# A change to a kernel

A Trainium2 kernel in raw Bass. Each change is traced through the code before it is run; then its result is given, and at the end why.

## The inputs

From the reference program:

~~~python
kernel_name = 'mk_conv_attn_hybrid_d4_conv_nchw128_0f295e'
~~~

The reference program's inputs, by name, type and shape:

~~~text
x: float32 [16, 128, 28, 28]
L0_conv_W: float32 [128, 128, 3, 3]
L1_conv_w1: float32 [128, 128, 3, 3]
L1_conv_w2: float32 [128, 128, 3, 3]
L1_conv_gamma1: float32 [128]
L1_conv_beta1: float32 [128]
L1_conv_mean1: float32 [128]
L1_conv_var1: float32 [128]
L1_conv_gamma2: float32 [128]
L1_conv_beta2: float32 [128]
L1_conv_mean2: float32 [128]
L1_conv_var2: float32 [128]
L2_attn_W: float32 [128, 128]
L2_attn_v: float32 [128]
L2_ffn_router_w: float32 [128, 8]
L2_ffn_router_b: float32 [8]
L2_ffn_expert_w: float32 [8, 128, 128]
L2_ffn_expert_b: float32 [8, 128]
L3_attn_W: float32 [384, 128]
L3_attn_b: float32 [384]
L3_ffn_sigma: float32 [16]
L3_ffn_phi: float32 [4096, 16]
L3_ffn_M_u: float32 [4, 3, 128, 128]
L3_ffn_M_phi_plus: float32 [4, 16, 128, 128]
L3_ffn_M_phi_minus: float32 [4, 16, 128, 128]
L3_ffn_log_weights: float32 [4]
L3_ffn_gumbel: float32 [4]
~~~

## The kernel

This version passes the check below. Parts that the changes do not touch are left out, as marked.

~~~python
from contextlib import ExitStack
import numpy as np
import concourse.bass as bass
from concourse import mybir
F32 = mybir.dt.float32
BF16 = mybir.dt.bfloat16
ALU = mybir.AluOpType
ACT = mybir.ActivationFunctionType
AX = mybir.AxisListType
RMAX = bass.bass_isa.ReduceOp.max
C = 128; HW = 28; T = HW * HW; PW = HW + 2; HALF = T // 2; ROWS = HW // 2
TAPS = 9; RING = 4; ROUND = 1.5 * 2.0 ** 23; LEVELS = 15.0
# ... lines 13 to 16 left out
def conv_layers(nc, ai, x1, NP):
    with ExitStack() as ctx:
# ... lines 19 to 30 left out
        xin = sb("xin", [128, 2, T])
        xn = sb("xn", [128, 2, PW, PW])
        rows3 = sb("rows3", [128, 2, PW, HW]); box = sb("box", [128, 2, HW, HW])
        ring = sb("ring", [128, RING, 4, 2 * T])
        stats = sb("stats", [128, 2, 2, 6]); mv = sb("mv", [128, 2, 2]); gmv = sb("gmv", [128, 2, 2]); pad = sb("pad", [128, 2])
        dev = sb("dev", [128, 2]); dev2 = sb("dev2", [128, 2]); gvar = sb("gvar", [128, 2]); gstd = sb("gstd", [128, 2]); grstd = sb("grstd", [128, 2])
        act1 = sb("act1", [128, 4, HALF]); actq = sb("actq", [128, 4, HALF]); xq = sb("xq", [128, 2, PW, PW], BF16)
        tmp = sb("tmp", [128, 4, HALF]); xout = sb("xout", [128, 2, T])
# ... lines 39 to 49 left out
        def _(sp):
            sp.dma_start(w0[:, :, :], ai["w0t"]).then_inc(s_ld, 16)
            sp.dma_start(w0_rows[:, :], ai["w0r"]).then_inc(s_st, 16)
            sp.dma_start(wq1[:, :, :], ai["w1t"]).then_inc(s_ld, 16)
            sp.dma_start(wq2[:, :, :], ai["w2t"]).then_inc(s_ld, 16)
            for n, k in enumerate(["gamma1", "gamma2", "beta1", "beta2", "mean1", "mean2", "var1", "var2"]):
                sp.dma_start(bn[:, n:n + 1], ai[k].rearrange("(c o) -> c o", o=1)).then_inc(s_ld, 16)
            sp.dma_start(xin[:, :, :], ai["x"][0:1].rearrange("a i c t -> c (a i) t")).then_inc(s_x, 16)
            with sp.Fori(0, NP - 1) as p:
                sp.wait_ge(s_x1, p + 1)
                sp.dma_start(xin[:, :, :], ai["x"][bass.ds(p + 1, 1)].rearrange("a i c t -> c (a i) t")).then_inc(s_x, 16)
                sp.wait_ge(s_o, 4 * p + 4)
                sp.dma_start(x1[bass.ds(p, 1)].rearrange("a i c t -> c (a i) t"), xout[:, :, :]).then_inc(s_st, 16)
            sp.wait_ge(s_o, 4 * NP)
            sp.dma_start(x1[NP - 1:NP].rearrange("a i c t -> c (a i) t"), xout[:, :, :]).then_inc(s_st, 16)
            sp.wait_ge(s_st, 16 * NP + 16)
# ... lines 66 to 95 left out
        def _(pe):
            pe.wait_ge(s_pool, 9)
            pe.matmul(psg[:, 0:4], group_avg[:, :], minus_half[:, 0:4], start=True, stop=True).then_inc(s_free, RING)
            with pe.Fori(0, NP) as p:
# ... lines 100 to 104 left out
                for ch in range(4):
                    pe.matmul(acc[:, ch, 0:HALF], zero_bf[:, 0:128], zero_bf[:, 128:128 + HALF], start=True, stop=False, skip_group_check=True)
                with pe.Fori(0, 3) as dy:
                    with pe.Fori(0, 3) as dx:
                        j = 9 * p + 3 * dy + dx
                        vec = act = 0
                        for r in range(32):
# ... lines 112 to 114 left out
                            for ch in range(4):
                                for g in range(4):
                                    mm = pe.matmul(acc[32 * g:32 * g + 32, ch, 0:HALF], onehot[:, 31 - r:63 - r], ring[:, r % RING, g, ch * HALF:(ch + 1) * HALF],
                                                   start=False, stop=False, skip_group_check=True)
# ... lines 119 to 121 left out
                for ch in range(4):
                    mm = pe.matmul(acc[:, ch, 0:HALF], minus_half[:, :], bx[:, ch * HALF:(ch + 1) * HALF], start=False, stop=True, skip_group_check=True)
                mm.then_inc(s_acc, 1)
                pe.wait_ge(s_x1, p + 1)
                for im in range(2):
                    for h in range(2):
                        for t in KEPT_TAPS:
                            y, x = t // 3, t % 3
                            mm = pe.matmul(acc[:, 2 * im + h, 0:HALF], wq1[:, t, :], xn[:, im, y + ROWS * h:y + ROWS * (h + 1), x:x + HW],
                                           start=(t == KEPT_TAPS[0]), stop=(t == KEPT_TAPS[-1]))
                        mm.then_inc(s_c1, 1)
                for im in range(2):
                    pe.wait_ge(s_q, 4 * p + 2 * im + 2)
                    for h in range(2):
                        for t in KEPT_TAPS:
                            y, x = t // 3, t % 3
                            mm = pe.matmul(acc[:, 2 * im + h, 0:HALF], wq2b[:, t, :], xq[:, im, y + ROWS * h:y + ROWS * (h + 1), x:x + HW],
# ... lines 139 to 141 left out
        def _(act):
# ... lines 143 to 145 left out
            act.activation(w0_neg[:, :, :], w0[:, :, :], ACT.Copy, scale=-1.0).then_inc(s_wact, 1)
# ... lines 147 to 149 left out
            with act.Fori(0, NP) as p:
# ... lines 151 to 161 left out
                for c in range(4):
                    act.wait_ge(s_c1, 4 * p + c + 1)
                    act.activation(act1[:, c, :], acc[:, c, 0:HALF], ACT.Relu, scale=bn_q[:, 0:1], bias=bn_shift[:, 0:1]).then_inc(s_a1, 1)
        @block.vector
        def _(dve):
# ... lines 167 to 197 left out
            with dve.Fori(0, NP) as p:
# ... lines 199 to 204 left out
                for im in range(2):
                    for h in range(2):
                        link(dve.bn_stats(stats[:, im, h, :], xin[:, im, h * HALF:(h + 1) * HALF]))
# ... lines 208 to 234 left out
                link(dve.tensor_scalar(tmp[:, :, :], acc[:, :, 0:HALF], -2.0, w0_sum[:, 0:1], ALU.mult, ALU.subtract))
# ... lines 236 to 246 left out
                for c in range(4):
                    im, h = c // 2, c % 2
                    dve.wait_ge(s_c2, 4 * p + c + 1)
                    ins = dve.scalar_tensor_tensor(out=tmp[:, c, :].rearrange("c (h w) -> c h w", w=HW), in0=acc[:, c, 0:HALF].rearrange("c (h w) -> c h w", w=HW), scalar=bn_q[:, 1:2],
# ... lines 251 to 258 left out
                    dve.tensor_scalar(xout[:, im, h * HALF:(h + 1) * HALF], tmp[:, c, :], 1.0 / LEVELS, None, ALU.mult).then_inc(s_o, 1)
# ... lines 260 to 266 left out
NK = 16
SEG = [(196, 392), (98, 196), (49, 98), (0, 49)]
HALVES = [((196, 392), [0]), ((0, 196), [1, 2, 3])]
QUART = HALF // 2
ORDER = [0, 4, 1, 3, 2, 5, 6]
POS = {blk: pos for pos, blk in enumerate(ORDER)}
STEPS = {0: 32, 4: 16, 1: 32, 3: 16, 2: 32, 5: 7}
PER_STEP = {0: 1, 4: 2, 1: 1, 3: 2, 2: 1, 5: 5}
START = {blk: sum(STEPS[o] for o in ORDER[:POS[blk]]) for blk in ORDER}
# ... lines 276 to 283 stand in the diff
    n = 2 if wd > 512 else 1
    return wd, n, wd // n
def buffer_of(blk):
    return 0 if width(blk)[1] == 2 else 1
def step_rows(blk, k):
    r0 = PER_STEP[blk] * k
    return list(range(r0, min(r0 + PER_STEP[blk], 32)))
SLOTS = [(blk, k) for blk in ORDER[:6] for k in range(STEPS[blk])]
assert len(SLOTS) == NS and NS % RINGS == 0
SLOT = max(4 * PER_STEP[blk] * width(blk)[0] for blk in ORDER[:6])
SUMS = []
for _blk, _k in SLOTS:
    SUMS.append((SUMS[-1] if SUMS else 0) + (4 * len(step_rows(_blk, _k)) if _blk < 5 else 1))
LEAD_DVE = RINGS - 1
LEAD_ACT = 3
USES = ["fill2", "fill3", "pt2a", "pt2b", "out2", "fill4", "pt3a", "pt3b", "out3", "fill5", "pt4a", "pt4b", "out4", "pt5a", "pt5b", "out5", "pt6a", "pt6b", "out6",
        "fill0a", "fill0b", "pt0a", "pt0b", "out0", "fill1a", "fill1b", "pt1a", "pt1b", "out1",
        "x0", "x1", "t0", "t1", "w0", "w1"]
USE = {name: j + 1 for j, name in enumerate(USES)}
OLD_USES = USE["out6"]; NEXT_USES = 6
AT_EVAC = 1
AT_OLD = {2: dict(fill=0, rowmax=1, exp=2, scale=3, pt=4, out=8), 3: dict(fill=2, rowmax=3, exp=4, scale=5, pt=12, out=16),
          4: dict(fill=10, rowmax=11, exp=12, scale=13, pt=20, out=24), 5: dict(fill=18, rowmax=19, exp=20, scale=21, pt=26, out=30), 6: dict(pt=32, out=36)}
AT_NEW = {0: dict(fill=38, rowmax=41, exp=42, scale=43, pt=44, out=48), 1: dict(fill=82, rowmax=85, exp=86, scale=87, pt=88, out=92)}
LN_AT = dict(stats=0, aggr=1, norm=3, turn=4, evac=5)
# ... lines 309 to 316 stand in the diff
    mixd = nc.dram_tensor("mix_scratch", (2 * NK, 128, 4, 128), F32, kind="Internal").ap()
    with ExitStack() as ctx:
        sb = lambda n, s, d=F32: ctx.enter_context(nc.sbuf_tensor("t_" + n, s, d))
# ... lines 320 to 326 stand in the diff
        wa = sb("wa", [128, 128]); rw = sb("rw", [128, 8]); rb = sb("rb", [128, 8]); eb = sb("eb", [8, 128]); lower = sb("lower", [128, 8, 8])
        wqkv = sb("wqkv", [128, 384]); bqk = sb("bqk", [128, 2]); bv = sb("bv", [128, 128])
        ew = sb("ew", [128, 1024]); half7 = sb("half7", [128, NT])
        sg = sb("sg", [128, 16]); lw = sb("lw", [128, 12]); sm8 = sb("sm8", [128, 12]); coef = sb("coef", [128, 4, 16])
        tok2 = sb("tok", [128, 2, NT, 128]); nrm2 = sb("nrm", [128, 2, NT, 128]); tokA = sb("tok_after", [128, NT, 128])
        proj2 = sb("proj", [128, 2, TP]); nrmT = sb("nrmT", [128, TP]); nrmU = sb("nrmU", [128, 2 + 1024])
        stats = sb("stats", [128, NT, 6]); mv = sb("mv", [128, NT, 2]); var = sb("var", [128, NT]); rstd = sb("rstd", [128, NT])
        small = sb("small", [128, 64]); pad = sb("pad", [128, 8]); corner = sb("corner", [128, TAIL * TAIL])
        S = sb("S", [128, NT, TP]); ring = sb("ring", [128, RINGS, SLOT]); PT = sb("PT", [128, NT, 128])
        ATw = sum(T - 128 * i for i in range(NT)); ATp = ATw + TP - T
        DW = T + TP + NT * 129 + ATp
        side = sb("side", [128, DW])
        def carver(t, size):
            off = [0]
            def carve(shape, parts=128):
                n = int(np.prod(shape)); a = t[0:parts, off[0]:off[0] + n]; off[0] += n
                assert off[0] <= size
                if len(shape) == 1: return a
                names = "abcd"[:len(shape)]
# ... lines 346 to 352 stand in the diff
        carve = carver(side, DW)
        mm_ = carve([NK, 128]); mdif = carve([NK, 128]); mu = carve([3, 128])
        carve = carver(side, DW)
        logit = carve([NT, 8]); prob = carve([NT, 8]); gt = carve([NT, 8, 8]); eq = carve([NT, 8, 8]); gateT = carve([TP], 8)
        carve = carver(side, DW)
        qT = carve([T]); kT = carve([TP]); vaug = carve([NT, 129]); AT = carve([ATp])
        assert NT * 144 + TP <= 2 * T + NT * 129 + TP - T
        zq, zmin = AT[:, 0:T], AT[:, T:2 * T]
        nrmA = AT[:, 0:TP].rearrange("p (t c) -> p t c", c=128)
        ATo = [sum(T - 128 * k for k in range(i)) for i in range(NT)]
        psS = pb("psS", [128, 2, 2, 512]); psF = pb("psF", [128, 512]); psC = pb("psC", [128, 512]); psB = pb("psB", [128, 1024])
        psZ = psS[:, 1, 1, 0:HALF].rearrange("p (a t) -> p a t", a=2)
        class Ev:
            def __init__(self, name, k): self.s = sem(name); self.k = k
# ... lines 367 to 370 left out
        x_in = Ev("x_in", 16)
        lnv = Ev("ln_var", 3); lns = Ev("ln_rstd", 3); lnB = Ev("ln_out", 3); pBT = Ev("ln_turned", 3); eBT = Ev("ln_channels", 3)
        lnv0 = Ev("ln0_var", 1); lns0 = Ev("ln0_rstd", 1); lnB0 = Ev("ln0_out", 1); tok_in = Ev("tokens_ready", 2)
        sums = Ev("sums", SUMS[-1]); th = Ev("tanhs", NS); csum = Ev("corner_sum", 1); cth = Ev("corner_tanh", 1); pK = Ev("corner_scored", 1)
        Sev = Ev("scores_out", 7); mx = Ev("row_max", 7); ex = Ev("exps", 7); eP = Ev("probs", 7)
        pL = Ev("logits", 1); sub8 = Ev("logits_less_max", 1); exp8 = Ev("logits_exp", 1); gate = Ev("gates", 1); pGT = Ev("gates_turned", 1); eGT = Ev("gates_turned_out", 1)
        pEB = Ev("expert_bias", 1); eEB = Ev("expert_bias_added", 1); pY = Ev("expert_out", 14); eY = Ev("expert_added", 14)
        pQ = Ev("qk_made", 2); zm = Ev("qk_min", 2); zexp = Ev("qk_exp", 2); qk = Ev("qk", 2); pV = Ev("v_made", 1); eV = Ev("v", 1)
# ... lines 379 to 385 stand in the diff
            v = ev.k * b + k
            if not isinstance(v, int) or v > 0:
                e.wait_ge(ev.s, v)
        def use(name, b):
            j = USE[name]
            if isinstance(b, int) and b == -1: return j - USE["out1"]
            if isinstance(b, int) and b == NI: return len(USES) * b + j - OLD_USES
            return len(USES) * b + j - (OLD_USES - NEXT_USES)
        def in_step(slot, due, tracks):
            for n, track in enumerate(tracks):
                while due[n] is not None and due[n] <= slot:
                    due[n] = next(track, None)
        def passes(e, prologue, one_pass, last):
            prologue()
            for b in range(3): one_pass(b, b % 2)
            trips = (NI - 4) // 2
# ... lines 402 to 404 left out
            one_pass(NI - 1, 1)
            last()
        no = lambda b, value: isinstance(b, int) and b == value
        def run(tracks, body):
            due = [next(track, None) for track in tracks]
            in_step(-1, due, tracks)
            body(lambda slot: in_step(slot, due, tracks))
            in_step(999, due, tracks)
        def alone(step):
# ... lines 414 to 416 left out
        def _(sp):
            for dst, src in ((wa[:, :], ai["wa"]), (rw[:, :], ai["rw"]), (eb[:, :], ai["eb"]), (wqkv[:, :], ai["wqkv"]), (ew[:, :], ai["ew"]),
                             (rb[:, :], ai["rb"].partition_broadcast(128)), (bv[:, :], ai["bqkv"][256:384].partition_broadcast(128)),
                             (bqk[:, 0:1], ai["bqkv"][0:128].rearrange("(c o) -> c o", o=1)), (bqk[:, 1:2], ai["bqkv"][128:256].rearrange("(c o) -> c o", o=1)),
                             (vcol[:, :], ai["v"].rearrange("(c o) -> c o", o=1)),
                             (sg[:, :], ai["sigma"].partition_broadcast(128)), (lw[:, 0:4], ai["lw"].partition_broadcast(128)), (lw[:, 4:8], ai["gum"].partition_broadcast(128))):
                sp.dma_start(dst, src).then_inc(s_ld, 16)
            def load_x(b, p):
                W(sp, sums, 1, b - 1)
                sp.dma_start(proj2[:, p, 0:T], x1[bass.ds(b, 1)].rearrange("a c t -> c (a t)")).then_inc(x_in.s, 16)
            def mix_setup():
                for i in range(4):
                    if i:
                        sp.wait_ge(s_brf, i)
                    sp.dma_start(mp, ai["mp"][i].rearrange("k d e -> d k e")).then_inc(s_br, 16)
                    sp.dma_start(mm_, ai["mm"][i].rearrange("k d e -> d k e")).then_inc(s_br, 16)
                    sp.dma_start(mu, ai["mu"][i].rearrange("k d e -> d k e")).then_inc(s_br, 16)
                    sp.wait_ge(s_mrun, i + 1)
                    sp.dma_start(mixd[:, :, i, :].rearrange("n d e -> d n e"), mrun.rearrange("p a b c -> p (a b) c")).then_inc(s_mst, 16)
                sp.wait_ge(s_mst, 64)
            def store(d):
# ... lines 438 to 452 stand in the diff
                if not no(b, 0) and not no(b, 1): load_mix(b - 2)
            def prologue():
                sp.wait_ge(s_pc, 10)
                load_x(0, 0)
            def last():
                load_mix(NI - 2)
                load_mix(NI - 1)
                store(NI - 1)
            passes(sp, prologue, one_pass, last)
            W(sp, stored, 0, NI)
        @block.gpsimd
        def _(pool):
            pool.memset(ident[:, :], 0.0).then_inc(s_pc, 1)
# ... lines 466 to 469 left out
            pool.memset(proj2[:, :, T:TP], 0.0).then_inc(s_pc, 1)
            pool.memset(side[:, :], 0.0).then_inc(s_pc, 1)
            pool.memset(S[:, :, T:TP], 0.0).then_inc(s_pc, 1)
            pool.memset(S[:, 6, 768:T], 0.0).then_inc(s_pc, 1)
            pool.memset(nrmU[:, :], 0.0).then_inc(s_pc, 1)
            pool.wait_ge(s_pc, 10)
            pool.affine_select(out=ident[:, :], in_=ident[:, :], compare_op=ALU.not_equal, fill=1.0, base=0, pattern=[[-1, 128]], channel_multiplier=1).then_inc(s_pc, 1)
# ... lines 477 to 483 left out
            def one_pass(b, p, bb=None):
                if not no(b, 0):
                    for k in range(3): root(lnv, lns, k + 1, b - 1)
                if not no(b, NI - 1): root(lnv0, lns0, 1, b + 1)
            def last():
                for k in range(3): root(lnv, lns, k + 1, NI - 1)
            passes(pool, lambda: root(lnv0, lns0, 1, 0), one_pass, last)
        @block.tensor
        def _(pe):
# ... lines 493 to 497 left out
            def transposes(src_of, dst_of, sem, ns=tiles):
                for t in ns:
                    ins = pe.transpose(dst_of(t), src_of(t), ident[0:src_of(t).shape[0], 0:src_of(t).shape[0]])
                ins.then_inc(sem, 1)
            def next_image(b, p, i):
                tok, nrm, proj = tok2[:, p], nrm2[:, p], proj2[:, p]
# ... lines 504 to 514 left out
                for h in range(2):
                    yield AT_NEXT["w"] + 2 * h
                    bank(f"w{h}", b)
                    pe.matmul(psF[:, 0:HALF], wa[:, :], proj[:, HALF * h:HALF * (h + 1)], start=True, stop=True).then_inc(s_fmade, 1)
# ... lines 519 to 530 left out
            def soft_old(blk, b, d, nrm):
                at = AT_OLD[blk]
                if blk < 6:
                    yield at["fill"]
                    W(pe, Sev, POS[blk] + 1, d)
                    fill(f"fill{blk}", blk, b, range(blk + 1, NT))
                yield at["pt"]
                W(pe, eP, blk + 1, d)
                turn_probs(f"pt{blk}a", blk, b, range(0, 4))
                yield at["pt"] + 2
                turn_probs(f"pt{blk}b", blk, b, range(4, 7))
                yield at["out"]
                attend(f"out{blk}", blk, b, nrm)
# ... lines 544 to 557 left out
            def after(d):
                def ln(L):
                    W(pe, lnB, L + 1, d)
                    transposes(lambda t: nrmA[:, t, :], lambda t: psB[:, 128 * t:128 * t + 128], pBT.s)
# ... lines 562 to 565 left out
                W(pe, eBT, 1, d)
                for t in tiles:
                    ins = pe.matmul(psB[:, 8 * t:8 + 8 * t], nrmT[:, 128 * t:128 * t + 128], rw[:, :], start=True, stop=True)
# ... lines 569 to 571 left out
                transposes(lambda t: prob[:, t, :], lambda t: psB[0:8, 128 * t:128 * t + 128], pGT.s)
                yield AT_MOE["bias"]
                W(pe, eGT, 1, d)
                for t in tiles:
                    ins = pe.matmul(psB[:, 128 * t:128 * t + 128], gateT[:, 128 * t:128 * t + 128], eb[:, :], start=True, stop=True)
                ins.then_inc(pEB.s, 1)
                for i in range(14):
# ... lines 579 to 582 left out
                    pe.matmul(psB[:, 512 * h:512 * h + 512], nrmT[:, 128 * t:128 * t + 128], ew[:, 512 * h:512 * h + 512], start=True, stop=True).then_inc(pY.s, 1)
                yield AT_LN[1] + LN_AT["turn"]
                ln(1)
                for a, at in ((0, AT_LIN["q"]), (1, AT_LIN["k"])):
                    yield at
                    if a == 0: W(pe, eBT, 2, d)
                    else: W(pe, zm, 1, d)
                    for h in range(2):
                        ins = pe.matmul(psB[:, 512 * h:512 * h + HALF], wqkv[:, 128 * a:128 * a + 128], nrmT[:, HALF * h:HALF * (h + 1)], start=True, stop=True)
# ... lines 592 to 594 left out
                for t in tiles:
                    ins = pe.matmul(psB[:, 128 * t:128 * t + 128], nrmT[:, 128 * t:128 * t + 128], wqkv[:, 256:384], start=True, stop=True)
                ins.then_inc(pV.s, 1)
                for i in tiles:
                    yield AT_LIN["a"] + 2 * i
                    wd = T - 128 * i
# ... lines 601 to 604 left out
                    for c0 in range(0, wd, 512):
                        c1 = min(wd, c0 + 512)
                        ins = pe.matmul(psB[:, o + c0:o + c1], kT[:, 128 * i:128 * i + 128], qT[:, 128 * i + c0:128 * i + c1], start=True, stop=True)
                    ins.then_inc(pAT.s, 1)
                for t in tiles:
                    yield AT_LIN["n"] + t
                    if t == 0: W(pe, eAT, 7, d)
                    if t >= 2: W(pe, eN, t - 1, d)
                    for i in range(t + 1):
                        ins = pe.matmul(psB[:, 512 * (t % 2):512 * (t % 2) + 129], AT[:, ATo[i] + 128 * (t - i):ATo[i] + 128 * (t - i) + 128], vaug[:, i, :], start=(i == 0), stop=(i == t))
# ... lines 615 to 629 stand in the diff
                def autoregressive(half):
                    (t0, t1), branches = HALVES[half]
                    W(pe, out_ready, half, d)
                    for j in range(3):
                        for s in branches:
                            lo, hi = SEG[s]
# ... lines 636 to 672 stand in the diff
                    part(*args)
            def one_pass(b, p, bb=None):
                tracks = []
                if not no(b, 0):
# ... lines 677 to 684 stand in the diff
                        if k == 0: W(pe, Sev, (-2, 0)[pos] if pos < 2 else pos - 1, b)
                        wd, nch, w = width(blk)
                        rows = step_rows(blk, k)
                        W(pe, th, st + 1, b)
                        for n, r in enumerate(rows):
                            for h in range(nch):
                                for q in range(4):
                                    g0 = (q * len(rows) + n) * wd if blk == 5 else (4 * n + q) * wd
                                    ins = pe.matmul(psS[32 * q:32 * q + 32, buf, h, 0:w], vhot[:, 31 - r:63 - r], ring[:, st % RINGS, g0 + h * w:g0 + h * w + w],
                                                    start=(r == 0), stop=(r == 31), skip_group_check=True)
                        ins.then_inc(s_credit, 1)
                        step(st)
                    W(pe, cth, 1, b)
                    for r in range(TAIL):
                        ins = pe.matmul(psS[0:32, 1, 0, CORNER_AT:CORNER_AT + TAIL], vhot[:, 31 - r:63 - r], corner[:, TAIL * r:TAIL * (r + 1)], start=(r == 0), stop=(r == TAIL - 1), skip_group_check=True)
# ... lines 700 to 707 stand in the diff
            act.wait_ge(s_set, 2)
            act.activation(sm8[:, 4:8], sm8[:, 0:4], ACT.Exp).then_inc(s_setp, 1)
            act.activation(sg[:, :], sg[:, :], ACT.Sqrt).then_inc(s_setp, 1)
            act.wait_ge(s_setp, 2)
            act.activation(sg[:, :], sg[:, :], ACT.Sqrt).then_inc(s_setp, 1)
            def next_image(b, p):
                proj = proj2[:, p]
                for h, (lo, hi) in enumerate(((0, 512), (512, T))):
                    yield AT_NEXT["tev"] + 2 * h
                    act.wait_ge(s_fmade, use(f"t{h}", b))
                    act.activation(proj[:, lo:hi], psF[:, 0:hi - lo], ACT.Copy).then_inc(s_fread, 1)
                for h in range(2):
                    yield AT_NEXT["wev"] + 2 * h
                    act.wait_ge(s_fmade, use(f"w{h}", b))
                    act.activation(proj[:, HALF * h:HALF * (h + 1)], psF[:, 0:HALF], ACT.Copy).then_inc(s_fread, 1)
            def soft(blk, d, at):
                yield at["exp"]
                R = TOK_ROWS[blk]
                W(act, mx, blk + 1, d)
                act.activation(S[0:R, blk, 0:T], S[0:R, blk, 0:T], ACT.Exp, bias=small[0:R, blk:blk + 1], accum_out=small[0:R, 8 + blk:9 + blk]).then_inc(ex.s, 1)
            def after(d):
                def ln(L):
                    W(act, pBT, L + 1, d)
                    if L < 2: act.activation(nrmT[:, :], psB[:, 0:TP], ACT.Copy).then_inc(eBT.s, 1)
                    else: act.activation(nrmU[:, 2:2 + T], psB[:, 0:T], ACT.Copy).then_inc(eBT.s, 1)
                yield AT_LN[0] + LN_AT["evac"]
                ln(0)
                yield AT_MOE["exp"]
                W(act, sub8, 1, d)
                act.activation(prob[:, :, :], logit[:, :, :], ACT.Exp).then_inc(exp8.s, 1)
                yield AT_MOE["evac"]
                W(act, pGT, 1, d)
                act.activation(gateT[:, :], psB[0:8, 0:TP], ACT.Copy).then_inc(eGT.s, 1)
                yield AT_LN[1] + LN_AT["evac"]
                ln(1)
                for a, at in ((0, AT_LIN["eq"]), (1, AT_LIN["ek"])):
                    yield at
                    W(act, zm, a + 1, d)
# ... lines 746 to 755 stand in the diff
                    act.activation(res, psB[:, 0:T], ACT.Copy).then_inc(eR.s, 1)
                for u in range(4 * NK):
                    at = AT_STU["conv"] + 2 * u + 1
                    if at - 2 < AT_STU["resev"] <= at:
                        yield AT_STU["resev"]
# ... lines 761 to 774 stand in the diff
                        n = 4 * len(step_rows(blk, k)) * width(blk)[0]
                        W(act, sums, SUMS[st], b)
                        act.activation(ring[:, st % RINGS, 0:n], ring[:, st % RINGS, 0:n], ACT.Tanh).then_inc(th.s, 1)
                        step(st - LEAD_ACT)
                    W(act, csum, 1, b)
# ... lines 780 to 786 stand in the diff
        def _(dve):
            class Chain:
                n = 0; turn = None
                def do(self, ins): self.n += 1; ins.then_inc(dch, 1)
                def sync(self): dve.wait_ge(dch, self.n if self.turn is None else token_layers.K * self.turn + self.n)
                def link(self, ins): self.do(ins); self.sync()
            c = Chain()
            dve.wait_ge(s_pc, 14)
            dve.wait_ge(s_ld, 16 * 13)
# ... lines 796 to 815 left out
            def mix_setup():
                for i in range(4):
# ... lines 818 to 831 left out
                    for k in range(NK):
                        if k % 2 == 0: yield at + 1 + k // 2
                        for eo, m in enumerate((msum, mdif)):
                            dst = mrun.rearrange("p a b c -> p (a b) c")[:, NK * eo + k, :]
# ... lines 836 to 842 left out
            def evac(blk, b):
# ... lines 844 to 847 left out
                dve.tensor_copy(S[0:R, blk, 128 * blk:T].rearrange("p (h w) -> p h w", h=nch), psS[0:R, buffer_of(blk), 0:nch, o:o + w]).then_inc(Sev.s, 1)
# ... lines 849 to 855 left out
            def filled(name, blk, b, lo, hi):
                dve.wait_ge(s_fmade, use(name, b))
                dve.tensor_copy(S[:, lo:hi, 128 * blk:128 * blk + 128], psF[:, 0:128 * (hi - lo)].rearrange("p (t c) -> p t c", c=128)).then_inc(s_fread, 1)
            def rowmax(blk, b, d, name):
# ... lines 860 to 862 left out
                dve.tensor_reduce(small[0:R, blk:blk + 1], S[0:R, blk, 0:T], AX.X, ALU.max, negate=True).then_inc(mx.s, 1)
            def scale(blk, d):
# ... lines 865 to 867 left out
                dve.tensor_scalar(S[0:R, blk, 0:T], S[0:R, blk, 0:T], small[0:R, 16 + blk:17 + blk], None, ALU.mult).then_inc(eP.s, 1)
            def turned(name, blk, b, lo, hi):
                R = TOK_ROWS[blk]
                dve.wait_ge(s_fmade, use(name, b))
                dve.tensor_copy(PT[:, lo:hi, 0:R], psF[:, 0:128 * (hi - lo)].rearrange("p (t c) -> p t c", c=128)[:, :, 0:R]).then_inc(s_fread, 1)
# ... lines 873 to 876 left out
            def soft_old(blk, b, d, tok):
                at = AT_OLD[blk]
                if blk < 6:
                    yield at["rowmax"]
                    filled(f"fill{blk}", blk, b, blk + 1, NT)
                    rowmax(blk, b, d, f"fill{blk}")
                    if blk == 5: rowmax(6, b, d, "fill5")
                    yield at["scale"]
                    scale(blk, d)
                    if blk == 5: scale(6, d)
                yield at["pt"] + 1
                turned(f"pt{blk}a", blk, b, 0, 4)
                yield at["pt"] + 3
                turned(f"pt{blk}b", blk, b, 4, 7)
                yield at["out"] + 1
                add_attended(f"out{blk}", blk, b, tok)
# ... lines 893 to 925 left out
            def next_image(b, p, i):
                tok, nrm = tok2[:, p], nrm2[:, p]
# ... lines 928 to 937 left out
            def after(d, b, p):
# ... lines 939 to 946 left out
                pl = psB[:, 0:56].rearrange("p (t e) -> p t e", e=8)
# ... lines 948 to 972 left out
                dve.tensor_tensor(tokA[:, :, :], tok[:, :, :], psB[:, 0:TP].rearrange("p (t c) -> p t c", c=128), ALU.add).then_inc(eEB.s, 1)
                W(dve, gate, 1, d)
                W(dve, eEB, 1, d)
                for i in range(14):
# ... lines 977 to 981 left out
                    for e in range(4):
                        ins = dve.scalar_tensor_tensor(out=tokA[0:R, t, :], in0=psB[0:R, 512 * h + 128 * e:512 * h + 128 * e + 128], scalar=prob[0:R, t, 4 * h + e:4 * h + e + 1], in1=tokA[0:R, t, :], op0=ALU.mult, op1=ALU.add)
# ... lines 984 to 990 left out
                for a, at_z, at_out in ((0, AT_LIN["zq"], AT_LIN["qout"]), (1, AT_LIN["zk"], AT_LIN["kout"])):
                    yield at_z
                    W(dve, pQ, a + 1, d)
                    c.link(dve.tensor_scalar(v2(zq), psB[:, :].rearrange("p (h w) -> p h w", h=2)[:, :, 0:HALF], bqk[:, a:a + 1], None, ALU.add))
# ... lines 995 to 997 left out
                    dve.scalar_tensor_tensor(out=(qT, kT[:, 0:T])[a], in0=zq, scalar=0.0, in1=zmin, op0=ALU.max, op1=ALU.add).then_inc(qk.s, 1)
# ... lines 999 to 1001 left out
                c.do(dve.tensor_tensor(vaug[:, :, 0:128], psB[:, 0:TP].rearrange("p (t c) -> p t c", c=128), bv[:, :].unsqueeze(1).to_broadcast([128, NT, 128]), ALU.add))
                c.sync()
                dve.memset(vaug[:, :, 128:129], 1.0).then_inc(eV.s, 1)
                for i in tiles:
                    yield AT_LIN["a"] + 2 * i + 1
                    wd = T - 128 * i; R = TOK_ROWS[i]
                    W(dve, pAT, i + 1, d)
                    o = 0 if wd > 512 else 512 * (i % 2)
                    ins = dve.tensor_tensor(AT[:, ATo[i]:ATo[i] + R], psB[:, o:o + R], causal[:, 0:R], ALU.mult)
                    if wd > R:
                        c.link(ins)
                        ins = dve.tensor_copy(AT[:, ATo[i] + R:ATo[i] + wd], psB[:, o + R:o + wd])
                    ins.then_inc(eAT.s, 1)
                for t in tiles:
# ... lines 1016 to 1018 left out
                    c.link(dve.tensor_scalar(small[0:R, 48 + t:49 + t], psB[0:R, o + 128:o + 129], 1e-6, None, ALU.add))
                    c.link(dve.reciprocal(small[0:R, 48 + t:49 + t], small[0:R, 48 + t:49 + t]))
                    dve.scalar_tensor_tensor(out=tokA[0:R, t, :], in0=psB[0:R, o:o + 128], scalar=small[0:R, 48 + t:49 + t], in1=tokA[0:R, t, :], op0=ALU.mult, op1=ALU.add).then_inc(eN.s, 1)
# ... lines 1022 to 1025 left out
            def spectral_out(d, half):
                yield AT_STU["out"][half]
                t0, t1 = HALVES[half][0]
                W(dve, eR, 1, d)
                W(dve, pZ, 2 * NK * (half + 1), d)
                r2 = res[:, 2 * t0:2 * t1].rearrange("p (t a) -> p a t", a=2)
                dve.tensor_tensor(r2, r2, psZ, ALU.add).then_inc(out_ready.s, 1)
            seen = {}
            def one_pass(b, p, bb=None):
                if bb is not None and c.turn is None: c.turn = bb; seen["at"] = c.n
                if bb is None and c.turn is not None:
                    K = c.n - seen["at"]
                    assert K == token_layers.K, K
                    c.turn = None; c.n = seen["at"] + K * ((NI - 4) // 2)
                proj = proj2[:, p]
                tracks = [evacs(b)]
                if not no(b, 0):
                    tracks += [last_evacs(b - 1)] + [soft_old(blk, b, b - 1, tok2[:, 1 - p]) for blk in range(2, 7)]
                tracks += [soft_new(blk, b, tok2[:, p]) for blk in range(2)]
                if not no(b, NI - 1): tracks.append(next_image(b, 1 - p, b + 1))
                if not no(b, 0): tracks.append(after(b - 1, b, 1 - p))
                if not no(b, 0) and not no(b, 1):
                    if not no(b, 2): tracks.append(spectral_out(b - 3, 1))
                    tracks.append(spectral_out(b - 2, 0))
                if no(b, 0): tracks.append(mix_setup())
                def body(step):
                    dve.wait_ge(s_fread, use("w1", b - 1))
                    for st, (blk, k) in enumerate(SLOTS):
                        rows = step_rows(blk, k); wd = T - 128 * blk
                        v = NS * b + st + 1 - RINGS
                        if not isinstance(v, int) or v > 0: dve.wait_ge(s_credit, v)
                        if blk < 5:
                            for n, r in enumerate(rows):
                                for q in range(4):
                                    i = 128 * blk + 32 * q + r; g = 4 * n + q
                                    dve.tensor_scalar(ring[:, st % RINGS, g * wd:(g + 1) * wd], proj[:, 128 * blk:T], proj[:, i:i + 1], None, ALU.add).then_inc(sums.s, 1)
                        else:
                            R = len(rows)
                            mine = proj[:, 128 * blk:128 * blk + 128].rearrange("p (q r) -> p q r", r=32)[:, :, rows[0]:rows[0] + R]
                            dve.tensor_tensor(ring[:, st % RINGS, 0:4 * R * wd].rearrange("p (q r w) -> p q r w", q=4, w=wd),
                                              proj[:, 128 * blk:T].unsqueeze(1).unsqueeze(1).to_broadcast([128, 4, R, wd]),
                                              mine.unsqueeze(3).to_broadcast([128, 4, R, wd]), ALU.add).then_inc(sums.s, 1)
                        step(st - LEAD_DVE)
                    pj = proj[:, T - TAIL:T]
                    dve.tensor_tensor(corner[:, :].rearrange("p (a b) -> p a b", a=TAIL), pj.unsqueeze(1).to_broadcast([128, TAIL, TAIL]), pj.unsqueeze(2).to_broadcast([128, TAIL, TAIL]), ALU.add).then_inc(csum.s, 1)
                due = [next(track, None) for track in tracks]
                body(lambda slot: in_step(slot, due, tracks))
                in_step(999, due, tracks)
            def last():
                run([last_evacs(NI - 1)] + [soft_old(blk, NI, NI - 1, tok2[:, 1]) for blk in range(2, 7)] + [after(NI - 1, NI, 1), spectral_out(NI - 3, 1), spectral_out(NI - 2, 0)], alone)
                run([spectral_out(NI - 2, 1), spectral_out(NI - 1, 0)], alone)
                W(dve, out_ready, 1, NI - 1)
                run([spectral_out(NI - 1, 1)], alone)
                W(dve, out_ready, 2, NI - 1)
            passes(dve, lambda: run([next_image(-1, 0, 0)], alone), one_pass, last)
token_layers.K = 348
def build(nc, ai, out, pairs):
    x1 = nc.dram_tensor("x1_scratch", (pairs, 2, 128, T), F32, kind="Internal").ap()
    conv_layers(nc, ai, x1, pairs)
    token_layers(nc, ai, x1.rearrange("p i c t -> (p i) c t"), out, 2 * pairs)
def kernel(**inputs):
# ... lines 1087 to 1092 left out
    phi = _np.zeros((2, 16, 128 + HALF), _np.float32)
    phi[:, :, 128:] = v["L3_ffn_phi"][:T].reshape(HALF, 2, 16).transpose(1, 2, 0)
    toep = phi.reshape(32, 128 + HALF)[:, 127 - _np.arange(128)[:, None] + _np.arange(HALF + 1)[None, :]].transpose(1, 0, 2)
    data = {
        "x": v["x"].reshape(8, 2, 128, T),
# ... lines 1098 to 1102 left out
        "wa": v["L2_attn_W"].T, "v": v["L2_attn_v"], "rw": v["L2_ffn_router_w"], "rb": v["L2_ffn_router_b"],
        "ew": v["L2_ffn_expert_w"].transpose(1, 0, 2).reshape(128, 1024), "eb": v["L2_ffn_expert_b"],
        "wqkv": v["L3_attn_W"].T, "bqkv": v["L3_attn_b"],
        "sigma": v["L3_ffn_sigma"], "lw": v["L3_ffn_log_weights"], "gum": v["L3_ffn_gumbel"], "toep": toep,
# ... lines 1107 to 1114 left out
    out = nc.dram_tensor("out_0_dram", (16, 128, T), _mybir.dt.float32, kind="ExternalOutput").ap()
# ... lines 1116 to 1118 left out
~~~

## The check

Each version is built for the chip and then run in the instruction-level simulator with its race detector on. The run must end, and the outputs must be finite and agree with the reference within bounds. A version can fail by a data race, a semaphore race, a deadlock, NaN or inf, wrong values, a read of memory that it has not written, or a refusal by the build. The simulator fills memory that was never written with NaN and refuses most reads of bytes that still belong to an earlier tile.

## Change 1, to the kernel above

~~~diff
--- before.py
+++ after.py
@@ -276,8 +276,8 @@
 NS = START[6]
 CORNER_AT = 480
 MIXES = 4
-FILTS = 4
-UTS = 3
+FILTS = 3
+UTS = 4
 LN_EPS = 1e-5
 def width(blk):
     wd = T - 128 * blk
@@ -309,8 +309,7 @@
 AT_LN = [38, 71, 107]
 AT_MOE = dict(logits=44, bias_add=45, exp=46, rank=47, rank2=48, gate=49, turn=50, evac=51, bias=52, bias_used=53, y=54)
 AT_LIN = dict(q=77, zq=78, eq=79, qout=80, k=79, zk=80, ek=81, kout=82, v=81, vout=82, a=83, n=98)
-AT_STU = dict(u=0, uev=1, res=14, resev=16, conv=3, ar=[5, 71], out=[70, 1])
-MIX_LAG = 4
+AT_STU = dict(u=124, uev=126, res=14, resev=16, conv=1, mix=7, ar=[5, 71], out=[70, 1])
 AT_NEXT = dict(x=98, tok=99, ln=113, t=117, tev=118, w=121, wev=122)
 AT_MIX = [2, 34, 66, 98]
 def token_layers(nc, ai, x1, out_dram, NI):
@@ -320,7 +319,7 @@
         pb = lambda n, s, d=F32: ctx.enter_context(nc.psum_tensor("t_" + n, s, d))
         sem = lambda n: ctx.enter_context(nc.semaphore("t_" + n))
         TW = HALF + 1
-        WORK = FILTS * TW + MIXES * 512 + 1024 + UTS * HALF + T
+        WORK = FILTS * 2 * TW + MIXES * 512 + 2048 + UTS * HALF + T
         work = sb("filter_work", [128, WORK])
         mixu = sb("mixu", [128, 4, 3, 128])
         ident = sb("ident", [128, 128]); causal = sb("causal", [128, 128]); vhot = sb("vhot", [128, 63]); vcol = sb("vcol", [128, 1])
@@ -346,7 +345,7 @@
                 return a.rearrange(f"p ({' '.join(names)}) -> p {' '.join(names)}", **{c: s for c, s in zip(names, shape)})
             return carve
         carve = carver(work, WORK)
-        toep = carve([FILTS, TW]); mixr = carve([MIXES, 4, 128]); U = carve([2, 4, 128]); UT = carve([UTS, HALF]); res = carve([T])
+        toep = carve([FILTS, 2, TW]); mixr = carve([MIXES, 4, 128]); U2 = carve([2, 2, 4, 128]); UT = carve([UTS, HALF]); res = carve([T])
         carve = carver(work, WORK)
         mp = carve([NK, 128]); mrun = carve([NK, 2, 128])
         msum = mp
@@ -379,7 +378,7 @@
         pAT = Ev("pairs", 7); eAT = Ev("pairs_out", 7); pN = Ev("lin_out", 7); eN = Ev("lin_added", 7)
         pU = Ev("times_turned", 2); eU = Ev("times", 1); pR = Ev("rest_turned", 1); eR = Ev("rest", 1); pC = Ev("filtered", 64); eC = Ev("filtered_out", 64); pZ = Ev("mixed", 64)
         out_ready = Ev("out_ready", 2); stored = Ev("stored", 16)
-        filt_in = [Ev(f"filter_in{i}", 16 * 4 * NK // FILTS) for i in range(FILTS)]
+        filt_in = Ev("filters_in", 16 * 2 * NK)
         mix_in = [Ev(f"mix_in{i}", 16 * 4 * NK // MIXES) for i in range(MIXES)]
         block = ctx.enter_context(nc.Block())
         def W(e, ev, k, b):
@@ -438,15 +437,20 @@
                 W(sp, out_ready, 2, d)
                 sp.dma_start(out_dram[bass.ds(d, 1)].rearrange("a c t -> c (a t)"), res).then_inc(stored.s, 16)
             def load_mix(d):
-                for u in range(4 * NK):
-                    half, n = divmod(u, 2 * NK)
+                def filters(j):
+                    half, n = divmod(2 * j, 2 * NK)
+                    cols = HALVES[half][0][1] + 1
+                    W(sp, pC, 2 * (j - FILTS) + 2, d)
+                    if j: W(sp, filt_in, 16 * j, d)
+                    sp.dma_start(toep[:, j % FILTS, :, 0:cols], ai["toep"][:, n:n + 2, 0:cols]).then_inc(filt_in.s, 16)
+                filters(0)
+                for m in range(4 * NK):
+                    half, n = divmod(m, 2 * NK)
                     m0, m1 = HALVES[half][1][0], HALVES[half][1][-1] + 1
-                    W(sp, pC, u - FILTS + 1, d)
-                    cols = HALVES[half][0][1] + 1
-                    sp.dma_start(toep[:, u % FILTS, 0:cols], ai["toep"][:, n, 0:cols]).then_inc(filt_in[u % FILTS].s, 16)
-                    W(sp, pZ, u - MIXES + 1, d)
-                    sp.dma_start(mixr[:, u % MIXES, m0:m1, :], mixd[n, :, m0:m1, :]).then_inc(mix_in[u % MIXES].s, 16)
-                    if u == MIXES - 1 and not no(d, 0): store(d - 1)
+                    if m % 2 == 0 and m + 2 < 4 * NK: filters(m // 2 + 1)
+                    W(sp, pZ, m - MIXES + 1, d)
+                    sp.dma_start(mixr[:, m % MIXES, m0:m1, :], mixd[n, :, m0:m1, :]).then_inc(mix_in[m % MIXES].s, 16)
+                    if m == MIXES - 1 and not no(d, 0): store(d - 1)
             def one_pass(b, p, bb=None):
                 if not no(b, NI - 1): load_x(b + 1, 1 - p)
                 if no(b, 0): mix_setup()
@@ -615,15 +619,17 @@
                     ins.then_inc(pN.s, 1)
                 yield AT_LN[2] + LN_AT["turn"]
                 ln(2)
-            def spectral(d):
+            def turn_u(d):
+                yield AT_STU["u"]
+                W(pe, eBT, 3, d)
+                for par in range(2):
+                    for i in range(4):
+                        c0 = 2 + par + 256 * i
+                        ins = pe.transpose(psB[:, 512 * par + 128 * i:512 * par + 128 * i + 128], nrmU[:, c0:c0 + 255:2], ident[:, :])
+                    ins.then_inc(pU.s, 1)
+            def spectral(d, p):
+                U = U2[:, p]
                 sums2 = lambda lo, hi, t0: psZ[:, :, lo - t0:hi - t0]
-                def turn_u():
-                    W(pe, eBT, 3, d)
-                    for par in range(2):
-                        for i in range(4):
-                            c0 = 2 + par + 256 * i
-                            ins = pe.transpose(psB[:, 512 * par + 128 * i:512 * par + 128 * i + 128], nrmU[:, c0:c0 + 255:2], ident[:, :])
-                        ins.then_inc(pU.s, 1)
                 def turn_res():
                     W(pe, eU, 1, d)
                     transposes(lambda t: tokA[:, t, :], lambda t: psB[:, 128 * t:128 * t + 128], pR.s)
@@ -636,37 +642,35 @@
                             c0 = 2 - j + 2 * lo
                             pe.matmul(sums2(lo, hi, t0), mixu[:, s, j, :], nrmU[:, c0:c0 + 2 * (hi - lo)].rearrange("p (t a) -> p a t", a=2), start=(j == 0 and s == branches[0]), stop=False, skip_group_check=True)
                 def conv(u):
-                    half, n = divmod(u, 2 * NK)
+                    j, par = divmod(u, 2)
+                    half, n = divmod(2 * j, 2 * NK)
                     (t0, t1), _ = HALVES[half]
-                    W(pe, filt_in[u % FILTS], 16 * (u // FILTS + 1), d)
+                    if par == 0: W(pe, filt_in, 16 * (j + 1), d)
                     W(pe, eC, u, d)
+                    out = psC[:, 0:HALF].rearrange("p (f t) -> p f t", f=2)
                     tiles_in = [i for i in range(4) if 128 * i < t1]
-                    for par in range(2):
-                        src = par if n < NK else 1 - par
-                        shift = 1 if (n >= NK and par == 0) else 0
-                        for i in tiles_in:
-                            c0 = max(t0, 128 * i)
-                            o = QUART * par - t0
-                            ins = pe.matmul(psC[:, o + c0:o + t1], U[:, src, i, :], toep[:, u % FILTS, 1 - shift + c0 - 128 * i:1 - shift + t1 - 128 * i],
-                                            start=(par == 0 and i == 0), stop=(par == 1 and i == tiles_in[-1]), skip_group_check=True)
+                    src = par if n < NK else 1 - par
+                    shift = 1 if (n >= NK and par == 0) else 0
+                    for i in tiles_in:
+                        c0 = max(t0, 128 * i)
+                        ins = pe.matmul(out[:, :, c0 - t0:t1 - t0], U[:, src, i, :], toep[:, j % FILTS, :, 1 - shift + c0 - 128 * i:1 - shift + t1 - 128 * i],
+                                        start=(i == 0), stop=(i == tiles_in[-1]), skip_group_check=True)
                     ins.then_inc(pC.s, 1)
-                def mixin(u):
-                    half, n = divmod(u, 2 * NK)
+                def mixin(m):
+                    j, f = divmod(m, 2)
+                    half, n = divmod(m, 2 * NK)
                     (t0, t1), branches = HALVES[half]
-                    W(pe, mix_in[u % MIXES], 16 * (u // MIXES + 1), d)
-                    W(pe, eC, u + 1, d)
+                    W(pe, mix_in[m % MIXES], 16 * (m // MIXES + 1), d)
+                    W(pe, eC, 2 * j + 2, d)
                     for s in branches:
                         lo, hi = SEG[s]
-                        ins = pe.matmul(sums2(lo, hi, t0), mixr[:, u % MIXES, s, :], UT[:, u % UTS, :].rearrange("p (a t) -> p a t", a=2)[:, :, lo - t0:hi - t0],
+                        ins = pe.matmul(sums2(lo, hi, t0), mixr[:, m % MIXES, s, :], UT[:, 2 * j % UTS:2 * j % UTS + 2, QUART * f + lo - t0:QUART * f + hi - t0],
                                         start=False, stop=(n == 2 * NK - 1), skip_group_check=True)
                     ins.then_inc(pZ.s, 1)
-                yield AT_STU["u"]
-                turn_u()
                 todo = [(AT_STU["res"], 0, turn_res, ())]
                 todo += [(AT_STU["ar"][half], 1, autoregressive, (half,)) for half in range(2)]
                 for u in range(4 * NK):
-                    at = AT_STU["conv"] + 2 * u
-                    todo += [(at, 3, conv, (u,)), (at + MIX_LAG, 2, mixin, (u,))]
+                    todo += [(AT_STU["conv"] + 2 * u, 3, conv, (u,)), (AT_STU["mix"] + 2 * u, 2, mixin, (u,))]
                 for at, _, part, args in sorted(todo, key=lambda x: x[:2]):
                     yield at
                     if part is conv and args == (0,): W(pe, eU, 1, d)
@@ -677,8 +681,8 @@
                     tracks += [soft_old(blk, b, b - 1, nrm2[:, 1 - p]) for blk in range(2, 7)]
                 tracks += [soft_new(blk, b, nrm2[:, p]) for blk in range(2)]
                 if not no(b, NI - 1): tracks.append(next_image(b, 1 - p, b + 1))
-                if not no(b, 0): tracks.append(after(b - 1))
-                if not no(b, 0) and not no(b, 1): tracks.append(spectral(b - 2))
+                if not no(b, 0): tracks += [after(b - 1), turn_u(b - 1)]
+                if not no(b, 0) and not no(b, 1): tracks.append(spectral(b - 2, p))
                 def body(step):
                     for st, (blk, k) in enumerate(SLOTS):
                         buf = buffer_of(blk); pos = POS[blk]
@@ -700,8 +704,8 @@
                     ins.then_inc(pK.s, 1)
                 run(tracks, body)
             def last():
-                run([soft_old(blk, NI, NI - 1, nrm2[:, 1]) for blk in range(2, 7)] + [after(NI - 1), spectral(NI - 2)], alone)
-                run([spectral(NI - 1)], alone)
+                run([soft_old(blk, NI, NI - 1, nrm2[:, 1]) for blk in range(2, 7)] + [after(NI - 1), turn_u(NI - 1), spectral(NI - 2, 0)], alone)
+                run([spectral(NI - 1, 1)], alone)
             passes(pe, lambda: run([next_image(-1, 0, 0)], alone), one_pass, last)
         @block.scalar
         def _(act):
@@ -746,10 +750,11 @@
                     act.activation(zmin, zmin, ACT.Exp).then_inc(zexp.s, 1)
                 yield AT_LN[2] + LN_AT["evac"]
                 ln(2)
-            def spectral(d):
+            def turn_u(d, p):
                 yield AT_STU["uev"]
                 W(act, pU, 2, d)
-                act.activation(U[:, :, :, :], psB[:, :].rearrange("p (a b c) -> p a b c", a=2, b=4), ACT.Copy).then_inc(eU.s, 1)
+                act.activation(U2[:, p], psB[:, :].rearrange("p (a b c) -> p a b c", a=2, b=4), ACT.Copy).then_inc(eU.s, 1)
+            def spectral(d):
                 def residual():
                     W(act, pR, 1, d)
                     W(act, stored, 0, d)
@@ -761,14 +766,14 @@
                         residual()
                     yield at
                     W(act, pC, u + 1, d)
-                    W(act, pZ, u - UTS + 1, d)
+                    W(act, pZ, u // 2 * 2 - 2, d)
                     act.activation(UT[:, u % UTS, :], psC[:, 0:HALF], ACT.Copy).then_inc(eC.s, 1)
             def one_pass(b, p, bb=None):
                 tracks = []
                 if not no(b, 0): tracks += [soft(blk, b - 1, dict(AT_OLD[blk], exp=AT_OLD[min(blk, 5)]["exp"])) for blk in range(2, 7)]
                 tracks += [soft(blk, b, AT_NEW[blk]) for blk in range(2)]
                 if not no(b, NI - 1): tracks.append(next_image(b, 1 - p))
-                if not no(b, 0): tracks.append(after(b - 1))
+                if not no(b, 0): tracks += [after(b - 1), turn_u(b - 1, 1 - p)]
                 if not no(b, 0) and not no(b, 1): tracks.append(spectral(b - 2))
                 def body(step):
                     for st, (blk, k) in enumerate(SLOTS):
@@ -780,7 +785,7 @@
                     act.activation(corner[:, :], corner[:, :], ACT.Tanh).then_inc(cth.s, 1)
                 run(tracks, body)
             def last():
-                run([soft(blk, NI - 1, dict(AT_OLD[blk], exp=AT_OLD[min(blk, 5)]["exp"])) for blk in range(2, 7)] + [after(NI - 1), spectral(NI - 2)], alone)
+                run([soft(blk, NI - 1, dict(AT_OLD[blk], exp=AT_OLD[min(blk, 5)]["exp"])) for blk in range(2, 7)] + [after(NI - 1), turn_u(NI - 1, 1), spectral(NI - 2)], alone)
                 run([spectral(NI - 1)], alone)
             passes(act, lambda: run([next_image(-1, 0)], alone), one_pass, last)
         @block.vector
~~~

### Trace

1. The diff in order.
   - FILTS goes 4→3 and UTS 3→4. AT_STU moves `u` and `uev` to 124/126, conv to 1 and mix to 7; MIX_LAG goes.
   - WORK and the carve: `toep` becomes [3,2,393], U becomes `U2`, `UT` has 4 slots.
   - Four `filt_in` semaphores become one of 512 per image.
   - `load_mix` fetches filters in pairs, with new waits on `pC` and `filt_in`.
   - PE: `turn_u` is its own track. `conv(u)` makes one parity of two filters in psC. `mixin(m)` reads two UT slots.
   - Tracks of `one_pass` and `last` on PE and ACT change.
   - ACT: `turn_u` writes `U2[:, p]`; the UT write waits `pZ, u // 2 * 2 - 2`.

2. Space. WORK grows from 6604 to 2358+2048+2048+1568+784 = 8806 floats. SLOT is 3200. RINGS is not printed. With RINGS 5, the printed tensors come to about 49,900 floats, 199,600 B, against the about 208 KiB usable that the Trainium skill's SBUF page gives. That fits. The mp/mrun carve needs 6144 floats, which also fits. PSUM is unchanged.

3. Does conv compute the right columns? Half 0 has t0,t1 = 196,392. Tile i=0 covers out columns 0:196 of both filters with start, so the whole 392 is opened. i=3 has c0=384, out 188:196, toep columns 1:9. The highest column read is 392, of 393 loaded. Half 1 loads 197 columns and reads up to 196. NK is even, so both filters of a pair lie on one side of `n < NK`. Shapes are [128,2,w] on both sides, N at most 392.

4. UT layout. ACT copies conv u into slot u%4 as [f,t]. mixin m=5 has j=2, f=1 and reads slots 0:2, columns 196+...; these are parities 0 and 1 of filter 5, matching `psZ[:, a, t]`. Reuse: u=4 overwrites slot 0, read by mixins 0 and 1, and waits pZ≥2. u=63 overwrites the slot of u=59 (pair 29, mixins 58,59) and waits pZ≥60. Correct.

5. Can PE and ACT stall? conv(u) at 1+2u waits eC≥u. By then mixins through u-3 were issued, so pZ reaches u-2, and the ACT copy u-1 needs at most u-3. mixin(m) at 7+2m needs conv through m+1, at 3+2m. No cycle appears. SP's filters(j+1) needs pC≥2j-2 and mixes through 2j-1 need pZ≥2j-4, both already reachable.

6. U2 parity. In pass b ACT writes image b-1 into 1-p, and spectral(b-2,p) reads p. Image 15 goes to slot 1 and 14 is read from slot 0 in `last`. Consistent. psB: turn_u at 124 follows ln(2) at 111, with eBT≥3 waited. The next psB writer is turn_res at slot 14 of the next pass, which waits eU 1 of that same image. nrmU is overwritten at 112, after the autoregressive reads at 5 and 71, and ACT waits pBT. Closed.

7. Filter counting. j runs 0..31, so 32·16 = 512 per image, matching the Ev. Within an image, j waits for 16·j before issuing, so one filter DMA is in flight.

8. Does the ring of three stay aligned across images? 32 is not a multiple of 3. Image d-1 leaves j=29 in slot 2, j=30 in slot 0, j=31 in slot 1. Image d starts again with j=0 in slot 0 and j=1 in slot 1. The guard `W(sp, pC, 2 * (j - FILTS) + 2, d)` gives, for j=0, 64d-4: conv(59), pair 29, done. For j=1 it gives 64d-2: conv(61), pair 30, done. But j=1 overwrites slot 1, held by pair 31, read by conv(62) and conv(63). The count guards the wrong pair by one. The old FILTS of 4 divided 64.

9. Does another wait cover it? For most passes SP runs `load_x(b + 1, 1 - p)` first, waiting for the first sum of pass b. DVE's slot 0 waits s_credit 135b+1-RINGS. With RINGS 3 or 5 that means PE finished at least slot 130 of the pass before, after step(127) with conv(63). So there it is ordered.

10. Pass NI-1 = 15 has `if not no(b, NI - 1)` false, so no load_x. load_mix(12) in pass 14 is followed directly by load_mix(13), and `last` runs load_mix(14) and load_mix(15) back to back. The last waits of load_mix(12) are at m=63: pZ≥60, so mixin(59) done. mixin(59) is at 7+118=125 with key 2; conv(62) is at 1+124=125 with key 3, so it comes after. conv(63) is at 127.

11. Slot 0 for filters(0) of image 13: conv(60) and conv(61), at 121 and 123, precede mixin(59) on PE. The tensor page of the Trainium skill says matmuls complete in program order, so slot 0 is safe.

12. Slot 1 for filters(1) of image 13: waits are pC≥64·13-2 and filt_in≥512·13+16. The second is met by DMAs alone: j=31 of image 12 and j=0 of image 13. Neither implies conv(62) or conv(63) has read slot 1. The first mix load comes after it and gives nothing. So the DMA writes `toep[:, 1, :, 0:393]` while PE may still read it for conv(62) and conv(63) of image 12. Conv(63) is two scoring slots after conv(62), so the overlap is likely in time as well.

13. Semaphore side. filters(0) has no filt_in wait (`if j:`), so j=31 of image 12 and j=0 of image 13 can both be unobserved by SP, and conv(62) waits for 512·13. The Trainium skill's DMA page warns that two DMAs in flight sharing a semaphore can fill one another's count. By time, j=31 was issued about eight slots earlier, so this is a weaker rival in practice.

14. Weighing. Layout, space, U2 and UT all close. What remains is the image boundary without load_x: an unordered DMA write of toep slot 1 against PE reads, present on every schedule as a missing edge, plus the shared-count ambiguity of filt_in. The memory conflict is the firmer of the two; the semaphore race is second. Wrong values would be only a consequence.

Verdict before the run: it fails with a data race (chance of passing: 10 in 100).

### Result

The version failed with a semaphore race.

~~~text
SemaphoreRace: SP (I-3570) increments semaphore 190:t_filters_in from 6656 to 6672 and is not ordered after PE (I-15125)'s wait for it >= 6656, which can be met by SP (I-3552) (incremented it to 6656) and also by this update: on hardware the wait may pass after either.
~~~

## Trying a fix

Step 13 holds: SP I-3552 is j=31 of image 12, PE I-15125 is conv(62) waiting for 6656, and SP I-3570 is filters(0) of image 13. Its wait must be restored, and steps 8 to 12's short `pC` guard at j=0 and j=1 mended too.

~~~diff
--- before.py
+++ after.py
@@ -441,6 +441,6 @@
                     half, n = divmod(2 * j, 2 * NK)
                     cols = HALVES[half][0][1] + 1
-                    W(sp, pC, 2 * (j - FILTS) + 2, d)
-                    if j: W(sp, filt_in, 16 * j, d)
+                    W(sp, pC, max(2 * (j - FILTS) + 2, 0), d)
+                    W(sp, filt_in, 16 * j, d)
                     sp.dma_start(toep[:, j % FILTS, :, 0:cols], ai["toep"][:, n:n + 2, 0:cols]).then_inc(filt_in.s, 16)
                 filters(0)
~~~

For j=0 SP now waits for 512d, so the new increment follows all those that conv(62) counts. The clamped guard waits for 64d convs before slots 0 and 1 are rewritten, which covers pair 31. Every load that those convs need is already issued, so no cycle appears, and no space or count changes. The mrun overlay is ordered before U2 through x_in of image 2. The remaining risk is a second fault in left-out lines or the SBUF total. Chance of passing: 85 in 100.

The patched version passed the check.

The run confirms the two-line patch under the check; the patched version was not run on a chip. The `filt_in` wait at j=0 and the clamped guard together cure the named race and the slot reuse, though no run tested either line alone. The try said that the wait "must be restored", but the kernel before the change had no such wait in SP, and by the waits the clamp alone would also order the named increment: `pC` at 64d means that `conv(63)` of the image before is done, so the wait of `conv(62)` is past. The `filt_in` wait alone would leave the reuse of slot 1 open. At j=0 the clamp asks for two convs more than the bytes of slot 0 need. The forecast's "ordered before U2 through x_in of image 2" rests on left-out lines.

## Why change 1 failed

An increment that a `>=` wait does not count, but that can fill its count, must be ordered after that wait, or after the increments it counts. Here neither order existed. Two transfers in flight on one semaphore can fill each other's count, as step 13 recalled, so on a chip PE could read filters not yet landed (not run). Before the change each slot had its own `filt_in` semaphore, and FILTS = 4 divided the 64 loads of an image. SP then waited, before each load, for the last reader of that slot, whose own wait on the same semaphore was already past.

The trace in hindsight. Steps 13 and 14 went wrong. Step 13 found this exact pair, then called it "a weaker rival in practice" because pair 31 was issued about eight slots earlier. That assumed a likely time gap counts as an order; no printed wait turns it into one.

Step 14 put the memory conflict first. SP's own order shows otherwise: `filters(0)` comes before `filters(1)`, the transfer that overwrites slot 1, so the shared count is exposed one transfer earlier. At the boundary into image 13 both edges are missing on every schedule.

The second fault stands in the failing code by its waits, though the message does not name it. The patched version lacks it: the clamped guard makes pair 1 of the next image wait for `conv(63)`, the last reader of slot 1.

To carry over. When per-slot DMA semaphores are merged into one count, check the first transfer of each new image as well as those inside it: something must order its increment after the previous image's last wait, or after the increments which that wait counts, and a gap in time is no such order. Check too that the slot count divides the loads per image, or that the reuse guard allows for the remainder.
